# A change to a kernel

A Trainium2 kernel in raw Bass. Each change is traced through the code before it is run; then its result is given, and at the end why.

## The kernel

This version passes the check below.

~~~python
from contextlib import ExitStack
import concourse.bass as bass
from concourse import mybir
F32 = mybir.dt.float32
F32R = mybir.dt.float32r
ALU = mybir.AluOpType
ACT = mybir.ActivationFunctionType
AX_X = mybir.AxisListType.X
P = 128
BANK = 512
RANKS = (8, 16, 32, 64)
def adaln_ffn(nc, x, layer0, layer12, b2, kernels, bias_k, wag, b, bt, gate_b, out):
    NB, C, H = x.shape
    O = b.shape[0]
    R = bt.shape[0]
    E = gate_b.shape[0]
    K = bias_k.shape[0]
    HID = layer0.shape[0]
    T = NB * C // P
    KC = H // P
    PAIRS = KC // 2
    RE = R + E
    NCOL = O + RE
    BANKS = 3
    CB = NCOL // BANKS
    UNROLL = 4
    ROW_BH, ROW_BL = 64, 96
    LAST_BANKS = (2, 0, 1)
    K_TRANSPOSE, K_LORA = 2, 4
    W_POOL = (0, 1, 3, 5, 7)
    assert P == 2 * C and HID == P and NB == C and KC == 8
    assert layer0.shape[1] == NB + HID + 1 and layer12.shape[1] == HID + K + 1 and wag.shape[1] == NCOL
    assert NCOL % (2 * BANKS) == 0 and CB <= BANK and O > (BANKS - 1) * CB
    assert len(RANKS) == E and RANKS[-1] == R == C and T % UNROLL == 0 and T * K <= BANK
    x_t = x.rearrange("(t b) c h -> t (b c) h", b=2)
    out_t = out.rearrange("(t b) c h -> t (b c) h", b=2)
    with ExitStack() as ctx:
        def sb(name, shape, dt=F32):
            return ctx.enter_context(nc.sbuf_tensor(name, shape, dt))
        def sem(name):
            return ctx.enter_context(nc.semaphore(name))
        xin = sb("xin", [P, UNROLL, H])
        wraw = sb("wraw", [P, KC, NCOL])
        ysum = wraw[:, 0:2, 0:H]
        xh = sb("xh", [P, 2, H], F32R)
        xl = sb("xl", [P, 2, H], F32R)
        bias_lo = sb("bias_lo", [P, 2, 2, P])
        hb = sb("hb", [P, 2, 2 * P])
        hh = sb("hh", [P, 2, KC, P], F32R)
        hl = sb("hl", [P, 2, KC, P], F32R)
        wth = sb("wth", [P, KC, NCOL], F32R)
        wtl = sb("wtl", [P, KC, NCOL], F32R)
        bt_h = sb("bt_h", [P, O], F32R)
        bt_l = sb("bt_l", [P, O], F32R)
        aggb = sb("aggb", [P, T, P])
        ident = sb("ident", [P, P])
        kern = sb("kern", [P, C, K])
        attp = sb("attp", [P, T, K])
        prod = sb("prod", [P, C, K])
        aggw = sb("aggw", [P, C])
        bd = sb("bd", [P, 2, 2 * P], F32R)
        gbias = sb("gbias", [P, RE])
        u = sb("u", [P, RE])
        pmax = sb("pmax", [P, E])
        um = sb("um", [P, R])
        usplit = sb("usplit", [P, 2 * R])
        ut_hl = sb("ut_hl", [P, P], F32R)
        ut_h1 = sb("ut_h1", [P, P], F32R)
        cw0 = sb("cw0", [P, NB + HID + 1])
        condt, w0, b0_col = cw0[:, 0:NB], cw0[:, NB:NB + HID], cw0[:, NB + HID:]
        cw12 = sb("cw12", [P, HID + K + 1])
        w1, w2, b1_col = cw12[:, 0:HID], cw12[:, HID:HID + K], cw12[:, HID + K:]
        b2r = sb("b2r", [NB, K])
        bk = sb("bk", [K, C])
        h1t = sb("h1t", [P, NB])
        h2t = sb("h2t", [P, NB])
        logit = sb("logit", [NB, K])
        expo = sb("expo", [NB, K])
        att = sb("att", [NB, K])
        sm = sb("sm", [NB, 4])
        warm = sb("warm", [1, 2])
        attt = sb("attt", [K, NB])
        aggbn = sb("aggbn", [NB, C])
        own = sb("own", [NB, 2, T])
        attd = sb("attd", [NB, 2 * T, K])
        ones = sb("ones", [NB, P])
        attbk = sb("attbk", [K, 4, C])
        own0 = sb("own0", [NB, 2, C])
        bt_raw = sb("bt_raw", [P, O])
        brow = sb("brow", [P, O])
        agg_scratch = nc.dram_tensor("agg_scratch", [NB, C], F32, kind="Internal").ap()
        p_out = ctx.enter_context(nc.psum_tensor("p_out", [P, 2, BANKS, BANK], F32))
        p_mix = ctx.enter_context(nc.psum_tensor("p_mix", [P, 2, BANK], F32))
        ps_h1 = p_out[:, 1, 0, 0:NB]
        ps_h2 = p_out[:, 1, 1, 0:NB]
        ps_logit = p_out[0:NB, 1, 0, P:P + K]
        ps_attp0 = p_out[:, 1, 1, P:P + K]
        ps_attt = p_out[0:K, 1, 2, 0:NB]
        ps_aggb0 = p_out[:, 1, 0, 2 * P:2 * P + 4 * C]
        ps_attp = p_out[:, 1, 1, 2 * P:2 * P + T * K]
        ps_aggbn = p_out[0:NB, 1, 2, P:P + C]
        s_ident = sem("s_ident")
        s_clear = sem("s_clear")
        s_cond0_in = sem("s_cond0_in")
        s_cond1_in = sem("s_cond1_in")
        s_cond2_in = sem("s_cond2_in")
        s_kern_in = sem("s_kern_in")
        s_bk_in = sem("s_bk_in")
        s_w_in = [sem(f"s_w_in{i}") for i in range(KC)]
        s_lora_in = sem("s_lora_in")
        s_gate_in = sem("s_gate_in")
        s_x_in = [sem(f"s_x_in{i}") for i in range(UNROLL)]
        s_stored = [sem(f"s_stored{i}") for i in range(2)]
        s_aggb_out = sem("s_aggb_out")
        s_aggb_in = sem("s_aggb_in")
        s_aggb0 = sem("s_aggb0")
        s_xl0 = sem("s_xl0")
        s_cond_mm = sem("s_cond_mm")
        s_gelu = sem("s_gelu")
        s_sm = sem("s_sm")
        s_exp = sem("s_exp")
        s_att = sem("s_att")
        s_attt = sem("s_attt")
        s_attd = sem("s_attd")
        s_attbk = sem("s_attbk")
        s_aggbn = sem("s_aggbn")
        s_attp = sem("s_attp")
        s_wt_hi = sem("s_wt_hi")
        s_wt_lo = sem("s_wt_lo")
        s_wt_pool = sem("s_wt_pool")
        s_bt_hi = sem("s_bt_hi")
        s_bt_lo = sem("s_bt_lo")
        s_prod = sem("s_prod")
        s_aggw = sem("s_aggw")
        s_xh = sem("s_xh")
        s_bdh = sem("s_bdh")
        s_xl = sem("s_xl")
        s_mix = sem("s_mix")
        s_bias = sem("s_bias")
        s_hb = sem("s_hb")
        s_hh = sem("s_hh")
        s_hl = sem("s_hl")
        s_main = sem("s_main")
        s_chain = sem("s_chain")
        s_um = sem("s_um")
        s_ut = sem("s_ut")
        s_utc = sem("s_utc")
        s_lora = sem("s_lora")
        s_y = sem("s_y")
        CHAIN = 4
        block = ctx.enter_context(nc.Block())
        def follows(i, j, n):
            return not isinstance(i, int) or i * UNROLL + j >= n
        def run(engine, step, first):
            for t in range(1, first):
                step(0, t)
            loops = (T - 2 - first) // UNROLL
            with engine.Fori(0, loops) as i:
                for j in range(first, first + UNROLL):
                    step(i, j)
            for t in range(first + loops * UNROLL, T - 1):
                step(t // UNROLL, t % UNROLL)
        def splits(i, j):
            return not isinstance(i, int) or i * UNROLL + j + 2 < T
        def bank_columns(n):
            return slice(n * CB, min((n + 1) * CB, O))
        @block.sync
        def _(sp):
            sp.dma_start(cw0[:, :], layer0).then_inc(s_cond0_in, 16)
            sp.dma_start(xin[:, 0, :], x_t[0]).then_inc(s_x_in[0], 16)
            sp.dma_start(b2r[:, :], b2.partition_broadcast(NB)).then_inc(s_cond2_in, 16)
            for h in (slice(0, C), slice(C, P)):
                sp.dma_start(kern[h, :, :], kernels).then_inc(s_kern_in, 16)
            sp.dma_start(bk[:, :], bias_k).then_inc(s_bk_in, 16)
            for k in range(KC):
                sp.dma_start(wraw[:, k, :], wag[k * P:(k + 1) * P, :]).then_inc(s_w_in[k], 16)
                if k == 2:
                    sp.dma_start(xin[:, 1, :], x_t[1]).then_inc(s_x_in[1], 16)
            sp.wait_ge(s_aggbn, 1)
            sp.dma_start(agg_scratch, aggbn[:, :]).then_inc(s_aggb_out, 16)
            sp.dma_start(xin[:, 2, :], x_t[2]).then_inc(s_x_in[2], 16)
            for h in (slice(0, R), slice(R, P)):
                sp.dma_start(bt_raw[h, :], bt).then_inc(s_lora_in, 16)
            sp.wait_ge(s_clear, 4)
            for r in (ROW_BH, ROW_BL):
                sp.dma_start(brow[r:r + 1, :], b.rearrange("(a o) -> a o", a=1)).then_inc(s_lora_in, 16)
            sp.dma_start(gbias[:, R:RE], gate_b.partition_broadcast(P)).then_inc(s_gate_in, 16)
            sp.wait_ge(s_aggb_out, 16)
            sp.dma_start(aggb[:, 2:, :].rearrange("p t n -> p (t n)"),
                         agg_scratch[4:, :].rearrange("b c -> (b c)").partition_broadcast(P)).then_inc(s_aggb_in, 16)
            sp.dma_start(xin[:, 3, :], x_t[3]).then_inc(s_x_in[3], 16)
            def store(i, j):
                sp.wait_ge(s_y, i * UNROLL + (j + 1))
                sp.dma_start(out_t[i * UNROLL + j], ysum[:, j % 2, :]).then_inc(s_stored[j % 2], 16)
            with sp.Fori(0, T // UNROLL - 1) as i:
                for j in range(UNROLL):
                    store(i, j)
                    sp.dma_start(xin[:, j, :], x_t[i * UNROLL + (j + UNROLL)]).then_inc(s_x_in[j], 16)
            for j in range(UNROLL - 1):
                store(T // UNROLL - 1, j)
            for m, n in enumerate(LAST_BANKS):
                cols = bank_columns(n)
                sp.wait_ge(s_y, T + m)
                sp.dma_start(out_t[T - 1][:, cols], ysum[:, (T - 1) % 2, cols]).then_inc(s_stored[(T - 1) % 2], 16)
            sp.wait_ge(s_stored[0], 16 * T // 2)
            sp.wait_ge(s_stored[1], 16 * (T // 2 + BANKS - 1))
        @block.gpsimd
        def _(pool):
            nc.gpsimd.memset(ident[:, :], 0.0).then_inc(s_ident, 1)
            nc.gpsimd.memset(own[:, :, :], 0.0).then_inc(s_ident, 1)
            nc.gpsimd.memset(own0[:, :, :], 0.0).then_inc(s_ident, 1)
            pool.wait_ge(s_ident, 3)
            nc.gpsimd.affine_select(out=ident[:, :], in_=ident[:, :], compare_op=ALU.not_equal, fill=1.0, base=0,
                                    pattern=[[-1, P]], channel_multiplier=1).then_inc(s_ident, 1)
            nc.gpsimd.affine_select(out=own[:, :, :], in_=own[:, :, :], compare_op=ALU.not_equal, fill=1.0, base=0,
                                    pattern=[[-1, 2], [-2, T]], channel_multiplier=1).then_inc(s_ident, 1)
            nc.gpsimd.affine_select(out=own0[:, :, :], in_=own0[:, :, :], compare_op=ALU.not_equal, fill=1.0, base=0,
                                    pattern=[[-1, 2], [0, C]], channel_multiplier=1).then_inc(s_ident, 1)
            nc.gpsimd.memset(gbias[:, :], 0.0).then_inc(s_clear, 1)
            nc.gpsimd.memset(brow[:, :], 0.0).then_inc(s_clear, 1)
            nc.gpsimd.memset(bd[:, :, :].bitcast(F32), 0.0).then_inc(s_clear, 1)
            nc.gpsimd.memset(ut_h1[:, :].bitcast(F32), 1.0).then_inc(s_clear, 1)
            def x_lo(t):
                pool.wait_ge(s_xh, t + 1)
                nc.gpsimd.tensor_tensor(xl[:, t % 2, :], xin[:, t, :], xh[:, t % 2, :].bitcast(F32),
                                        ALU.subtract).then_inc(s_xl0, 1)
            def w_lo(k):
                pool.wait_ge(s_wt_hi, k + 1)
                nc.gpsimd.tensor_tensor(wtl[:, k, :], wraw[:, k, :], wth[:, k, :].bitcast(F32),
                                        ALU.subtract).then_inc(s_wt_pool, 1)
            x_lo(0)
            pool.wait_ge(s_ident, 6)
            pool.wait_ge(s_att, 1)
            nc.gpsimd.tensor_tensor(attd[:, :, :],
                                    own[:, :, :].rearrange("p d t -> p (d t)").unsqueeze(2).broadcast_to([NB, 2 * T, K]),
                                    att[:, :].unsqueeze(1).broadcast_to([NB, 2 * T, K]), ALU.mult).then_inc(s_attd, 1)
            w_lo(W_POOL[0])
            w_lo(W_POOL[1])
            x_lo(1)
            for k in W_POOL[2:]:
                w_lo(k)
            x_lo(2)
        @block.scalar
        def _(act):
            act.wait_ge(s_sm, 1)
            nc.scalar.activation(warm[:, 1:2], warm[:, 0:1], ACT.Gelu)
            act.dma_start(cw12[:, :], layer12).then_inc(s_cond1_in, 16)
            def w_hi(k):
                act.wait_ge(s_w_in[k], 16)
                nc.scalar.activation(wth[:, k, :], wraw[:, k, :], ACT.Copy).then_inc(s_wt_hi, 1)
            def x_hi(i, j):
                act.wait_ge(s_x_in[j % UNROLL], i * 16 + 16 * (j // UNROLL + 1))
                if follows(i, j, 2):
                    act.wait_ge(s_mix, i * PAIRS * UNROLL + PAIRS * (j - 1))
                nc.scalar.activation(xh[:, j % 2, :], xin[:, j % UNROLL, :], ACT.Copy).then_inc(s_xh, 1)
            def bd_hi(i, j):
                act.wait_ge(s_aggw, i * UNROLL + (j + 1))
                nc.scalar.activation(bd[0:C, j % 2, 0:C], aggw[0:C, :], ACT.Copy)
                nc.scalar.activation(bd[C:P, j % 2, C:P], aggw[C:P, :], ACT.Copy).then_inc(s_bdh, 1)
            def hidden_hi(i, j, g):
                act.wait_ge(s_hb, i * PAIRS * UNROLL + (PAIRS * j + g + 1))
                if g == 0 and follows(i, j, 2):
                    act.wait_ge(s_main, i * UNROLL + (j - 1))
                dst = hh[:, j % 2, 2 * g:2 * g + 2, :].rearrange("p k n -> p (k n)")
                nc.scalar.activation(dst, hb[:, g % 2, :], ACT.Copy).then_inc(s_hh, 1)
            def u_transposed(i, j):
                act.wait_ge(s_ut, i * UNROLL + (j + 1))
                if follows(i, j, 1):
                    act.wait_ge(s_lora, i * UNROLL + j)
                src = p_mix[:, 0, 0:P]
                nc.scalar.activation(ut_hl[:, :], src, ACT.Copy)
                nc.scalar.activation(ut_h1[0:R, :], src[0:R, :], ACT.Copy).then_inc(s_utc, 1)
            act.wait_ge(s_cond0_in, 16)
            act.wait_ge(s_cond_mm, 1)
            nc.scalar.activation(h1t[:, :], ps_h1, ACT.Gelu, bias=b0_col).then_inc(s_gelu, 1)
            act.wait_ge(s_cond1_in, 16)
            act.wait_ge(s_cond_mm, 2)
            nc.scalar.activation(h2t[:, :], ps_h2, ACT.Gelu, bias=b1_col).then_inc(s_gelu, 1)
            nc.scalar.activation(warm[:, 1:2], warm[:, 0:1], ACT.Exp)
            act.wait_ge(s_sm, 4)
            nc.scalar.activation(expo[:, :], logit[:, :], ACT.Exp, bias=sm[:, 1:2],
                                 accum_out=sm[:, 2:3]).then_inc(s_exp, 1)
            w_hi(0)
            w_hi(1)
            act.wait_ge(s_clear, 4)
            bd_hi(0, 0)
            w_hi(2)
            hidden_hi(0, 0, 0)
            hidden_hi(0, 0, 1)
            act.wait_ge(s_xh, 1)
            x_hi(0, 1)
            hidden_hi(0, 0, 2)
            hidden_hi(0, 0, 3)
            w_hi(3)
            w_hi(4)
            bd_hi(0, 1)
            for k in range(5, KC):
                w_hi(k)
            x_hi(0, 2)
            for g in range(PAIRS):
                hidden_hi(0, 1, g)
                if g == 1:
                    bd_hi(0, 2)
            act.wait_ge(s_lora_in, 16 * 4)
            nc.scalar.activation(bt_h[:, :], bt_raw[:, :], ACT.Copy).then_inc(s_bt_hi, 1)
            nc.scalar.activation(bt_l[R:P, :], brow[R:P, :], ACT.Copy).then_inc(s_bt_hi, 1)
            def step(i, j):
                hidden_hi(i, j + 1, 0)
                u_transposed(i, j - 1)
                if splits(i, j):
                    x_hi(i, j + 2)
                    bd_hi(i, j + 2)
                for g in range(1, PAIRS):
                    hidden_hi(i, j + 1, g)
            run(act, step, 2)
            u_transposed(0, T - 2)
            u_transposed(0, T - 1)
        @block.vector
        def _(dve):
            def w_lo(k):
                dve.wait_ge(s_wt_hi, k + 1)
                nc.vector.tensor_tensor(wtl[:, k, :], wraw[:, k, :], wth[:, k, :].bitcast(F32),
                                        ALU.subtract).then_inc(s_wt_lo, 1)
            def mixing_weights(i, j, weights=None):
                t = i * UNROLL + j
                weights = attp[:, t, :] if weights is None else weights
                nc.vector.tensor_tensor(prod[:, :, :], kern[:, :, :], weights.unsqueeze(1).broadcast_to([P, C, K]),
                                        ALU.mult).then_inc(s_prod, 1)
                dve.wait_ge(s_prod, t + 1)
                nc.vector.reduce_sum(aggw[:, :], prod[:, :, :], AX_X).then_inc(s_aggw, 1)
            def bd_lo(i, j):
                dve.wait_ge(s_bdh, i * UNROLL + (j + 1))
                for h in (slice(0, C), slice(C, P)):
                    last = nc.vector.tensor_tensor(bd[h, j % 2, P + h.start:P + h.stop], aggw[h, :],
                                                   bd[h, j % 2, h].bitcast(F32), ALU.subtract)
                last.then_inc(s_xl, 1)
            def x_lo(i, j):
                dve.wait_ge(s_xh, i * UNROLL + (j + 1))
                nc.vector.tensor_tensor(xl[:, j % 2, :], xin[:, j % UNROLL, :], xh[:, j % 2, :].bitcast(F32),
                                        ALU.subtract)
            def hidden(i, j, g):
                done = i * PAIRS * UNROLL + (PAIRS * j + g + 1)
                dve.wait_ge(s_mix, done)
                bias = aggb[:, i * UNROLL + j, :].unsqueeze(1).broadcast_to([P, 2, P])
                pair = p_mix[:, g % 2, :].rearrange("p (k a n) -> p a k n", k=2, a=2)
                nc.vector.tensor_tensor(bias_lo[:, g % 2, :, :], pair[:, 1], bias, ALU.add).then_inc(s_bias, 1)
                dve.wait_ge(s_bias, done)
                nc.vector.tensor_tensor(hb[:, g % 2, :].rearrange("p (k n) -> p k n", k=2), pair[:, 0],
                                        bias_lo[:, g % 2, :, :], ALU.add).then_inc(s_hb, 1)
            def hidden_lo(i, j, g):
                dve.wait_ge(s_hh, i * PAIRS * UNROLL + (PAIRS * j + g + 1))
                hs = hh[:, j % 2, 2 * g:2 * g + 2, :].rearrange("p k n -> p (k n)")
                ls = hl[:, j % 2, 2 * g:2 * g + 2, :].rearrange("p k n -> p (k n)")
                nc.vector.tensor_tensor(ls, hb[:, g % 2, :], hs.bitcast(F32), ALU.subtract).then_inc(s_hl, 1)
            def residual(i, j):
                dve.wait_ge(s_lora, i * UNROLL + (j + 1))
                if follows(i, j, 2):
                    dve.wait_ge(s_stored[j % 2], i * 16 * (UNROLL // 2) + 16 * (j // 2))
                full = (BANKS - 1) * CB
                nc.vector.tensor_tensor(ysum[:, j % 2, 0:full].rearrange("p (a n) -> p a n", n=CB),
                                        p_out[:, j % 2, 0:BANKS - 1, 0:CB],
                                        xin[:, j % UNROLL, 0:full].rearrange("p (a n) -> p a n", n=CB), ALU.add)
                nc.vector.tensor_tensor(ysum[:, j % 2, full:O], p_out[:, j % 2, BANKS - 1, 0:O - full],
                                        xin[:, j % UNROLL, full:O], ALU.add).then_inc(s_y, 1)
            def last_residual():
                q, slot = (T - 1) % 2, (T - 1) % UNROLL
                dve.wait_ge(s_stored[q], 16 * (T // 2 - 1))
                for m, n in enumerate(LAST_BANKS):
                    cols = bank_columns(n)
                    dve.wait_ge(s_lora, T + m)
                    nc.vector.tensor_tensor(ysum[:, q, cols], p_out[:, q, n, 0:cols.stop - cols.start],
                                            xin[:, slot, cols], ALU.add).then_inc(s_y, 1)
            def route(i, j):
                done = i * CHAIN * UNROLL + CHAIN * j
                dve.wait_ge(s_main, i * UNROLL + (j + 1))
                nc.vector.tensor_tensor(u[:, :], p_out[:, j % 2, BANKS - 1, CB - RE:CB], gbias[:, :],
                                        ALU.add).then_inc(s_chain, 1)
                dve.wait_ge(s_chain, done + 1)
                for e in range(1, E):
                    last = nc.vector.reduce_max(pmax[:, e:e + 1], u[:, R:R + e + 1], AX_X)
                last.then_inc(s_chain, 1)
                dve.wait_ge(s_chain, done + 2)
                nc.vector.tensor_copy(um[:, 0:RANKS[0]], u[:, 0:RANKS[0]])
                for e in range(1, E):
                    cols = slice(RANKS[e - 1], RANKS[e])
                    before = u[:, R:R + 1] if e == 1 else pmax[:, e - 1:e]
                    last = nc.vector.scalar_tensor_tensor(
                        out=um[:, cols], in0=before.broadcast_to([P, RANKS[e] - RANKS[e - 1]]),
                        scalar=pmax[:, E - 1:E], in1=u[:, cols], op0=ALU.is_lt, op1=ALU.mult)
                last.then_inc(s_chain, 1)
                dve.wait_ge(s_chain, done + 3)
                if follows(i, j, 1):
                    dve.wait_ge(s_ut, i * UNROLL + j)
                nc.vector.tensor_copy(usplit[:, 0:R].bitcast(F32R), um[:, :]).then_inc(s_chain, 1)
                dve.wait_ge(s_chain, done + 4)
                nc.vector.tensor_tensor(usplit[:, R:2 * R], um[:, :], usplit[:, 0:R], ALU.subtract).then_inc(s_um, 1)
            nc.vector.memset(warm[:, :], 0.0).then_inc(s_sm, 1)
            nc.vector.memset(ones[:, :], 1.0)
            dve.wait_ge(s_x_in[0], 16)
            nc.vector.tensor_copy(xh[:, 0, :], xin[:, 0, :]).then_inc(s_xh, 1)
            dve.wait_ge(s_cond2_in, 16)
            dve.wait_ge(s_cond_mm, 3)
            nc.vector.tensor_tensor(logit[:, :], ps_logit, b2r[:, :], ALU.add).then_inc(s_sm, 1)
            dve.wait_ge(s_sm, 2)
            nc.vector.reduce_max(sm[:, 0:1], logit[:, :], AX_X).then_inc(s_sm, 1)
            dve.wait_ge(s_sm, 3)
            nc.vector.tensor_scalar_mul(sm[:, 1:2], sm[:, 0:1], -1.0).then_inc(s_sm, 1)
            dve.wait_ge(s_exp, 1)
            nc.vector.reciprocal(sm[:, 3:4], sm[:, 2:3]).then_inc(s_sm, 1)
            dve.wait_ge(s_sm, 5)
            nc.vector.tensor_scalar(att[:, :], expo[:, :], sm[:, 3:4], None, ALU.mult).then_inc(s_att, 1)
            dve.wait_ge(s_kern_in, 16 * 2)
            dve.wait_ge(s_cond_mm, 4)
            mixing_weights(0, 0, ps_attp0)
            dve.wait_ge(s_cond_mm, 5)
            dve.wait_ge(s_bk_in, 16)
            nc.vector.tensor_tensor(attbk[:, :, :], ps_attt[:, 0:4].unsqueeze(2).broadcast_to([K, 4, C]),
                                    bk[:, :].unsqueeze(1).broadcast_to([K, 4, C]), ALU.mult).then_inc(s_attbk, 1)
            nc.vector.tensor_copy(attt[:, :], ps_attt).then_inc(s_attt, 1)
            bd_lo(0, 0)
            dve.wait_ge(s_cond_mm, 6)
            nc.vector.tensor_copy(aggb[:, 0:2, :].rearrange("p t n -> p (t n)"), ps_aggb0).then_inc(s_aggb0, 1)
            dve.wait_ge(s_aggb0, 1)
            hidden(0, 0, 0)
            hidden(0, 0, 1)
            hidden_lo(0, 0, 0)
            hidden_lo(0, 0, 1)
            hidden(0, 0, 2)
            hidden(0, 0, 3)
            dve.wait_ge(s_cond_mm, 7)
            nc.vector.tensor_copy(aggbn[:, :], ps_aggbn).then_inc(s_aggbn, 1)
            hidden_lo(0, 0, 2)
            hidden_lo(0, 0, 3)
            w_lo(2)
            dve.wait_ge(s_cond_mm, 8)
            nc.vector.tensor_copy(attp[:, :, :].rearrange("p t k -> p (t k)"), ps_attp).then_inc(s_attp, 1)
            dve.wait_ge(s_attp, 1)
            mixing_weights(0, 1)
            w_lo(4)
            bd_lo(0, 1)
            w_lo(6)
            hidden(0, 1, 0)
            hidden(0, 1, 1)
            hidden_lo(0, 1, 0)
            mixing_weights(0, 2)
            hidden_lo(0, 1, 1)
            hidden(0, 1, 2)
            hidden(0, 1, 3)
            bd_lo(0, 2)
            hidden_lo(0, 1, 2)
            hidden_lo(0, 1, 3)
            dve.wait_ge(s_bt_hi, 1)
            nc.vector.tensor_tensor(bt_l[0:R, :], bt_raw[0:R, :], bt_h[0:R, :].bitcast(F32),
                                    ALU.subtract).then_inc(s_bt_lo, 1)
            dve.wait_ge(s_bt_hi, 2)
            nc.vector.tensor_tensor(bt_l[ROW_BL:ROW_BL + 1, :], brow[ROW_BL:ROW_BL + 1, :],
                                    bt_l[ROW_BL:ROW_BL + 1, :].bitcast(F32), ALU.subtract).then_inc(s_bt_lo, 1)
            dve.wait_ge(s_gate_in, 16)
            dve.wait_ge(s_aggb_in, 16)
            def step(i, j):
                route(i, j - 1)
                hidden(i, j + 1, 0)
                if splits(i, j):
                    mixing_weights(i, j + 2)
                hidden_lo(i, j + 1, 0)
                hidden(i, j + 1, 1)
                if splits(i, j):
                    x_lo(i, j + 2)
                    bd_lo(i, j + 2)
                hidden_lo(i, j + 1, 1)
                hidden(i, j + 1, 2)
                residual(i, j - 1)
                hidden_lo(i, j + 1, 2)
                hidden(i, j + 1, 3)
                hidden_lo(i, j + 1, 3)
            run(dve, step, 3)
            route(0, T - 2)
            residual(0, T - 2)
            route(0, T - 1)
            last_residual()
        @block.tensor
        def _(pe):
            def mix(i, j, k):
                g, q = k // 2, j % 2
                if k == 0:
                    pe.wait_ge(s_xl, i * UNROLL + (j + 1))
                if k == 0 and not follows(i, j, 3):
                    pe.wait_ge(s_xl0, j + 1)
                if k % 2 == 0 and (g >= 2 or follows(i, j, 1)):
                    pe.wait_ge(s_hb, i * PAIRS * UNROLL + (PAIRS * j + g - 1))
                if k == 4 and follows(i, j, 2):
                    pe.wait_ge(s_utc, i * UNROLL + (j - 1))
                cols = slice(k * P, (k + 1) * P)
                at = k % 2 * 2 * P
                nc.tensor.matmul(p_mix[:, g % 2, at:at + 2 * P], xh[:, q, cols], bd[:, q, :], start=True, stop=False)
                last = nc.tensor.matmul(p_mix[:, g % 2, at:at + P], xl[:, q, cols], bd[:, q, 0:P],
                                        start=False, stop=True)
                if k % 2 == 1:
                    last.then_inc(s_mix, 1)
            def main(i, j, k, bank_range=range(BANKS)):
                q = j % 2
                for m, (h, w) in enumerate(((hh, wth), (hh, wtl), (hl, wth))):
                    for n in bank_range:
                        last = nc.tensor.matmul(p_out[:, q, n, 0:CB], h[:, q, k, :], w[:, k, n * CB:(n + 1) * CB],
                                                start=k == 0 and m == 0, stop=k == KC - 1 and m == 2)
                if k == KC - 1 and BANKS - 1 in bank_range:
                    last.then_inc(s_main, 1)
            def transpose_u(i, j):
                pe.wait_ge(s_um, i * UNROLL + (j + 1))
                nc.tensor.transpose(p_mix[:, 0, 0:P], usplit[:, :], ident[:, :]).then_inc(s_ut, 1)
            def lora(i, j, bank_range=range(BANKS)):
                pe.wait_ge(s_utc, i * UNROLL + (j + 1))
                for n in bank_range:
                    cols = bank_columns(n)
                    o = p_out[:, j % 2, n, 0:cols.stop - cols.start]
                    nc.tensor.matmul(o, ut_hl[:, :], bt_h[:, cols], start=False, stop=False, skip_group_check=True)
                    last = nc.tensor.matmul(o, ut_h1[:, :], bt_l[:, cols], start=False, stop=True,
                                            skip_group_check=True)
                last.then_inc(s_lora, 1)
            pe.wait_ge(s_cond0_in, 16)
            nc.tensor.matmul(ps_h1, w0, condt, start=True, stop=True).then_inc(s_cond_mm, 1)
            pe.wait_ge(s_gelu, 1)
            pe.wait_ge(s_cond1_in, 16)
            nc.tensor.matmul(ps_h2, w1, h1t[:, :], start=True, stop=True).then_inc(s_cond_mm, 1)
            pe.wait_ge(s_gelu, 2)
            nc.tensor.matmul(ps_logit, h2t[:, :], w2, start=True, stop=True).then_inc(s_cond_mm, 1)
            pe.wait_ge(s_ident, 6)
            pe.wait_ge(s_att, 1)
            nc.tensor.matmul(ps_attp0, own0[:, :, :].rearrange("b d c -> b (d c)"), att[:, :],
                             start=True, stop=True).then_inc(s_cond_mm, 1)
            nc.tensor.transpose(ps_attt, att[:, :], ident[0:NB, 0:NB]).then_inc(s_cond_mm, 1)
            pe.wait_ge(s_attbk, 1)
            nc.tensor.matmul(ps_aggb0, ones[0:K, :], attbk[:, :, :].rearrange("k b c -> k (b c)"),
                             start=True, stop=True).then_inc(s_cond_mm, 1)
            for k in range(KC // 2):
                mix(0, 0, k)
            pe.wait_ge(s_attt, 1)
            nc.tensor.matmul(ps_aggbn, attt[:, :], bk[:, :], start=True, stop=True).then_inc(s_cond_mm, 1)
            pe.wait_ge(s_attd, 1)
            for d in range(2):
                last = nc.tensor.matmul(ps_attp[d * C:(d + 1) * C, :], ones[:, 0:C],
                                        attd[:, d * T:(d + 1) * T, :].rearrange("b t k -> b (t k)"),
                                        start=True, stop=True)
            last.then_inc(s_cond_mm, 1)
            for k in range(KC):
                if k < 2:
                    mix(0, 0, KC // 2 + 2 * k)
                    mix(0, 0, KC // 2 + 2 * k + 1)
                if k >= KC // 2:
                    mix(0, 1, 2 * k - KC)
                    mix(0, 1, 2 * k - KC + 1)
                if k % 2 == 0:
                    pe.wait_ge(s_hl, k // 2 + 1)
                pe.wait_ge(s_wt_hi, k + 1)
                if k in W_POOL:
                    pe.wait_ge(s_wt_pool, W_POOL.index(k) + 1)
                else:
                    pe.wait_ge(s_wt_lo, k + 1 - sum(c < k for c in W_POOL))
                main(0, 0, k)
            pe.wait_ge(s_aggbn, 1)
            pe.wait_ge(s_attp, 1)
            def step(i, j):
                for k in range(KC):
                    mix(i, j + 1, k)
                    if k % 2 == 0:
                        pe.wait_ge(s_hl, i * PAIRS * UNROLL + (PAIRS * j + k // 2 + 1))
                    if k == 0 and follows(i, j, 2):
                        pe.wait_ge(s_y, i * UNROLL + (j - 1))
                    main(i, j, k)
                    if k == K_TRANSPOSE:
                        pe.wait_ge(s_hb, i * PAIRS * UNROLL + (PAIRS * j + PAIRS + 1))
                        transpose_u(i, j - 1)
                    if k == K_LORA and not follows(i, j, 2):
                        pe.wait_ge(s_bt_lo, 2)
                    if k == K_LORA:
                        lora(i, j - 1)
            run(pe, step, 2)
            pe.wait_ge(s_y, T - 2)
            for m, n in enumerate(LAST_BANKS):
                for k in range(KC):
                    if m == 0 and k % 2 == 0:
                        pe.wait_ge(s_hl, PAIRS * (T - 1) + k // 2 + 1)
                    main(0, T - 1, k, (n,))
                if m == 0:
                    transpose_u(0, T - 2)
                if m == 1:
                    lora(0, T - 2)
            pe.wait_ge(s_utc, T - 1)
            transpose_u(0, T - 1)
            for n in LAST_BANKS:
                lora(0, T - 1, (n,))
def kernel(**inputs):
    import numpy as np
    import concourse.bacc as bacc
    from concourse.bass_utils import run_bass_kernel_spmd
    layer = {name: inputs[f"L0_cond_{name}"] for name in ("W0", "b0", "W1", "b1", "W2", "b2", "weight", "bias_k")}
    ffn = {name: inputs[f"L0_ffn_{name}"] for name in ("W", "b", "A", "B", "gate_w", "gate_b")}
    laid_out = {
        "x": inputs["x"],
        "layer0": np.concatenate([inputs["cond_128"].T, layer["W0"], layer["b0"][:, None]], axis=1),
        "layer12": np.concatenate([layer["W1"], layer["W2"], layer["b1"][:, None]], axis=1),
        "b2": layer["b2"],
        "kernels": np.transpose(layer["weight"][..., 0], (2, 1, 0)),
        "bias_k": layer["bias_k"],
        "wag": np.concatenate([ffn["W"].T, ffn["A"].T, ffn["gate_w"].T], axis=1),
        "b": ffn["b"],
        "bt": ffn["B"].T,
        "gate_b": ffn["gate_b"],
    }
    nc = bacc.Bacc("TRN2", target_bir_lowering=False, num_devices=1)
    arrays, args = {}, []
    for name, a in laid_out.items():
        a = np.ascontiguousarray(a)
        arrays[f"in_{name}"] = a
        args.append(nc.dram_tensor(f"in_{name}", a.shape, mybir.dt.from_np(a.dtype), kind="ExternalInput").ap())
    shape = inputs["x"].shape
    args.append(nc.dram_tensor("out_0", shape, F32, kind="ExternalOutput").ap())
    adaln_ffn(nc, *args)
    result = run_bass_kernel_spmd(nc, [arrays], core_ids=[0])
    return result.results[0]["out_0"]
~~~

## The check

Each version is built for the chip and then run in the instruction-level simulator with its race detector on. The run must end, and the outputs must be finite and agree with the reference within bounds. A version can fail by a data race, a semaphore race, a deadlock, NaN or inf, wrong values, a read of memory that it has not written, or a refusal by the build. The simulator fills memory that was never written with NaN and refuses most reads of bytes that still belong to an earlier tile.

## Change 1, to the kernel above

~~~diff
--- before.py
+++ after.py
@@ -96,7 +96,7 @@
         ps_logit = p_out[0:NB, 1, 0, P:P + K]
         ps_attp0 = p_out[:, 1, 1, P:P + K]
         ps_attt = p_out[0:K, 1, 2, 0:NB]
-        ps_aggb0 = p_out[:, 1, 0, 2 * P:2 * P + 4 * C]
+        ps_aggb = (p_out[:, 1, 0, 2 * P:3 * P], p_out[:, 1, 1, 3 * P:4 * P])
         ps_attp = p_out[:, 1, 1, 2 * P:2 * P + T * K]
         ps_aggbn = p_out[0:NB, 1, 2, P:P + C]
         s_ident = sem("s_ident")
@@ -174,10 +174,11 @@
             sp.dma_start(bk[:, :], bias_k).then_inc(s_bk_in, 16)
             for k in range(KC):
                 sp.dma_start(wraw[:, k, :], wag[k * P:(k + 1) * P, :]).then_inc(s_w_in[k], 16)
-                if k == 2:
+                if k == 4:
                     sp.dma_start(xin[:, 1, :], x_t[1]).then_inc(s_x_in[1], 16)
-            sp.wait_ge(s_aggbn, 1)
-            sp.dma_start(agg_scratch, aggbn[:, :]).then_inc(s_aggb_out, 16)
+                if k == 5:
+                    sp.wait_ge(s_aggbn, 1)
+                    sp.dma_start(agg_scratch, aggbn[:, :]).then_inc(s_aggb_out, 16)
             sp.dma_start(xin[:, 2, :], x_t[2]).then_inc(s_x_in[2], 16)
             for h in (slice(0, R), slice(R, P)):
                 sp.dma_start(bt_raw[h, :], bt).then_inc(s_lora_in, 16)
@@ -236,10 +237,17 @@
                                     att[:, :].unsqueeze(1).broadcast_to([NB, 2 * T, K]), ALU.mult).then_inc(s_attd, 1)
             w_lo(W_POOL[0])
             w_lo(W_POOL[1])
+            w_lo(W_POOL[2])
             x_lo(1)
-            for k in W_POOL[2:]:
-                w_lo(k)
+            w_lo(W_POOL[3])
+            w_lo(W_POOL[4])
             x_lo(2)
+            pool.wait_ge(s_bt_hi, 1)
+            nc.gpsimd.tensor_tensor(bt_l[0:R, :], bt_raw[0:R, :], bt_h[0:R, :].bitcast(F32),
+                                    ALU.subtract).then_inc(s_bt_lo, 1)
+            pool.wait_ge(s_bt_hi, 2)
+            nc.gpsimd.tensor_tensor(bt_l[ROW_BL:ROW_BL + 1, :], brow[ROW_BL:ROW_BL + 1, :],
+                                    bt_l[ROW_BL:ROW_BL + 1, :].bitcast(F32), ALU.subtract).then_inc(s_bt_lo, 1)
         @block.scalar
         def _(act):
             act.wait_ge(s_sm, 1)
@@ -281,29 +289,31 @@
             nc.scalar.activation(expo[:, :], logit[:, :], ACT.Exp, bias=sm[:, 1:2],
                                  accum_out=sm[:, 2:3]).then_inc(s_exp, 1)
             w_hi(0)
-            w_hi(1)
             act.wait_ge(s_clear, 4)
             bd_hi(0, 0)
+            w_hi(1)
             w_hi(2)
             hidden_hi(0, 0, 0)
             hidden_hi(0, 0, 1)
+            w_hi(3)
+            w_hi(4)
+            hidden_hi(0, 0, 2)
             act.wait_ge(s_xh, 1)
             x_hi(0, 1)
-            hidden_hi(0, 0, 2)
             hidden_hi(0, 0, 3)
-            w_hi(3)
-            w_hi(4)
+            w_hi(5)
+            w_hi(6)
             bd_hi(0, 1)
-            for k in range(5, KC):
-                w_hi(k)
+            w_hi(7)
             x_hi(0, 2)
-            for g in range(PAIRS):
-                hidden_hi(0, 1, g)
-                if g == 1:
-                    bd_hi(0, 2)
+            hidden_hi(0, 1, 0)
+            hidden_hi(0, 1, 1)
+            bd_hi(0, 2)
             act.wait_ge(s_lora_in, 16 * 4)
             nc.scalar.activation(bt_h[:, :], bt_raw[:, :], ACT.Copy).then_inc(s_bt_hi, 1)
+            hidden_hi(0, 1, 2)
             nc.scalar.activation(bt_l[R:P, :], brow[R:P, :], ACT.Copy).then_inc(s_bt_hi, 1)
+            hidden_hi(0, 1, 3)
             def step(i, j):
                 hidden_hi(i, j + 1, 0)
                 u_transposed(i, j - 1)
@@ -419,26 +429,28 @@
             nc.vector.tensor_copy(attt[:, :], ps_attt).then_inc(s_attt, 1)
             bd_lo(0, 0)
             dve.wait_ge(s_cond_mm, 6)
-            nc.vector.tensor_copy(aggb[:, 0:2, :].rearrange("p t n -> p (t n)"), ps_aggb0).then_inc(s_aggb0, 1)
+            nc.vector.tensor_copy(aggb[:, 0, :], ps_aggb[0]).then_inc(s_aggb0, 1)
             dve.wait_ge(s_aggb0, 1)
             hidden(0, 0, 0)
             hidden(0, 0, 1)
             hidden_lo(0, 0, 0)
             hidden_lo(0, 0, 1)
+            dve.wait_ge(s_cond_mm, 7)
+            nc.vector.tensor_copy(aggbn[:, :], ps_aggbn).then_inc(s_aggbn, 1)
+            w_lo(2)
             hidden(0, 0, 2)
             hidden(0, 0, 3)
-            dve.wait_ge(s_cond_mm, 7)
-            nc.vector.tensor_copy(aggbn[:, :], ps_aggbn).then_inc(s_aggbn, 1)
             hidden_lo(0, 0, 2)
             hidden_lo(0, 0, 3)
-            w_lo(2)
-            dve.wait_ge(s_cond_mm, 8)
+            dve.wait_ge(s_cond_mm, 9)
             nc.vector.tensor_copy(attp[:, :, :].rearrange("p t k -> p (t k)"), ps_attp).then_inc(s_attp, 1)
+            nc.vector.tensor_copy(aggb[:, 1, :], ps_aggb[1]).then_inc(s_aggb0, 1)
             dve.wait_ge(s_attp, 1)
             mixing_weights(0, 1)
             w_lo(4)
             bd_lo(0, 1)
             w_lo(6)
+            dve.wait_ge(s_aggb0, 2)
             hidden(0, 1, 0)
             hidden(0, 1, 1)
             hidden_lo(0, 1, 0)
@@ -449,16 +461,11 @@
             bd_lo(0, 2)
             hidden_lo(0, 1, 2)
             hidden_lo(0, 1, 3)
-            dve.wait_ge(s_bt_hi, 1)
-            nc.vector.tensor_tensor(bt_l[0:R, :], bt_raw[0:R, :], bt_h[0:R, :].bitcast(F32),
-                                    ALU.subtract).then_inc(s_bt_lo, 1)
-            dve.wait_ge(s_bt_hi, 2)
-            nc.vector.tensor_tensor(bt_l[ROW_BL:ROW_BL + 1, :], brow[ROW_BL:ROW_BL + 1, :],
-                                    bt_l[ROW_BL:ROW_BL + 1, :].bitcast(F32), ALU.subtract).then_inc(s_bt_lo, 1)
             dve.wait_ge(s_gate_in, 16)
-            dve.wait_ge(s_aggb_in, 16)
             def step(i, j):
                 route(i, j - 1)
+                if not follows(i, j, 2):
+                    dve.wait_ge(s_aggb_in, 16)
                 hidden(i, j + 1, 0)
                 if splits(i, j):
                     mixing_weights(i, j + 2)
@@ -530,25 +537,27 @@
                              start=True, stop=True).then_inc(s_cond_mm, 1)
             nc.tensor.transpose(ps_attt, att[:, :], ident[0:NB, 0:NB]).then_inc(s_cond_mm, 1)
             pe.wait_ge(s_attbk, 1)
-            nc.tensor.matmul(ps_aggb0, ones[0:K, :], attbk[:, :, :].rearrange("k b c -> k (b c)"),
-                             start=True, stop=True).then_inc(s_cond_mm, 1)
-            for k in range(KC // 2):
-                mix(0, 0, k)
-            pe.wait_ge(s_attt, 1)
-            nc.tensor.matmul(ps_aggbn, attt[:, :], bk[:, :], start=True, stop=True).then_inc(s_cond_mm, 1)
+            for d in range(2):
+                nc.tensor.matmul(ps_aggb[d], ones[0:K, :],
+                                 attbk[:, 2 * d:2 * d + 2, :].rearrange("k b c -> k (b c)"),
+                                 start=True, stop=True).then_inc(s_cond_mm, 1)
+                if d == 0:
+                    for k in range(KC // 2):
+                        mix(0, 0, k)
+                    pe.wait_ge(s_attt, 1)
+                    nc.tensor.matmul(ps_aggbn, attt[:, :], bk[:, :], start=True, stop=True).then_inc(s_cond_mm, 1)
             pe.wait_ge(s_attd, 1)
             for d in range(2):
                 last = nc.tensor.matmul(ps_attp[d * C:(d + 1) * C, :], ones[:, 0:C],
                                         attd[:, d * T:(d + 1) * T, :].rearrange("b t k -> b (t k)"),
                                         start=True, stop=True)
             last.then_inc(s_cond_mm, 1)
+            for k in range(KC // 2, KC):
+                mix(0, 0, k)
             for k in range(KC):
-                if k < 2:
-                    mix(0, 0, KC // 2 + 2 * k)
-                    mix(0, 0, KC // 2 + 2 * k + 1)
-                if k >= KC // 2:
-                    mix(0, 1, 2 * k - KC)
-                    mix(0, 1, 2 * k - KC + 1)
+                if k > KC // 2:
+                    mix(0, 1, 2 * (k - KC // 2 - 1))
+                    mix(0, 1, 2 * (k - KC // 2 - 1) + 1)
                 if k % 2 == 0:
                     pe.wait_ge(s_hl, k // 2 + 1)
                 pe.wait_ge(s_wt_hi, k + 1)
@@ -557,6 +566,9 @@
                 else:
                     pe.wait_ge(s_wt_lo, k + 1 - sum(c < k for c in W_POOL))
                 main(0, 0, k)
+            mix(0, 1, KC - 2)
+            mix(0, 1, KC - 1)
+            pe.wait_ge(s_aggb0, 2)
             pe.wait_ge(s_aggbn, 1)
             pe.wait_ge(s_attp, 1)
             def step(i, j):
~~~

### Trace

1. Hunks in order.
- H1: `ps_aggb0` becomes `ps_aggb`: p_out[:,1] bank 0 columns 256:384, and bank 1 columns 384:512.
- H2 (SP): the x_t[1] load moves to k==4; the `s_aggbn` wait and the agg_scratch store move to k==5.
- H3 (Pool): order w_lo 0,1,3, x_lo(1), w_lo 5,7, x_lo(2); the two `bt_l` subtracts arrive (s_bt_hi, s_bt_lo).
- H4 (ACT): prologue reordered (s_w_in, s_wt_hi, s_hb, s_xh, s_aggw, s_bt_hi).
- H5 (DVE): aggb copy split in two, s_aggb0 reaches 2; aggbn copy earlier at s_cond_mm 7; attp copy at 9.
- H6 (DVE): bt_l subtracts removed; `s_aggb_in` wait moves into step.
- H7 (PE): two aggb matmuls, s_cond_mm renumbered; mix(0,0,4..7) before main; mix(0,1,*) at k>4.
- H8 (PE): mix(0,1,6), mix(0,1,7), wait s_aggb0>=2.

2. Shapes. C=64, NB=64, T=32, H=1024, PAIRS=4. Each aggb matmul has moving attbk[:,2d:2d+2,:], 128 columns, matching the 128-column destinations. Bank 1 holds ps_h2 0:64, ps_attp0 128:128+K, ps_attp 256:256+32K, ps_aggb[1] 384:512. Do ps_attp and ps_aggb[1] overlap? Only if K>4. K is not printed; the remaining assert allows K up to 16. K≤4 is the value that makes the layout disjoint.

3. s_cond_mm counts on PE: h1=1, h2=2, logit=3, attp0=4, attt=5, aggb[0]=6, aggbn=7 (inside d==0), aggb[1]=8, attp=9. DVE waits 6 for aggb[0], 7 for aggbn, 9 for attp and aggb[1]. Matmuls complete in program order, per the Trainium skill, TensorE: Matmul & The Clock Gate, so 9 covers 8. The numbering agrees.

4. PSUM bank ordering of the new accesses.
- Bank 0: aggb[0] write follows `pe.wait_ge(s_attbk, 1)`, which follows DVE's logit read through the s_sm chain. DVE copy after 6. Next PE write to bank 0 of slot 1 is main(0,1), after `pe.wait_ge(s_aggb0, 2)`.
- Bank 1: the last DVE read before aggb[1] is `prod` from ps_attp0, waited on by s_prod before attbk is issued; PE waits s_attbk. ACT's ps_h2 read is behind s_gelu 2. Both DVE copies wait 9, after all bank-1 writes. main(0,1) waits s_aggb0 2 and s_attp 1.
- Bank 2: ps_aggbn write after s_attt 1, and s_attbk for the other ps_attt reader; DVE copy at 7; PE waits s_aggbn before step.
start=True clears bits, not data, so with K≤4 aggb[1] survives the attp matmuls. No conflict found.

5. Does SP's wait at k==5 close a cycle? SP has issued w0..w5 and x1 before it. s_aggbn needs DVE hidden(0,0,0/1) (s_mix 2 from mix(0,0,0..3), needing bd_lo(0,0) and x_lo(0)), hidden_lo(0,0,0/1) (s_hh 2), and count 7. Of the w loads, ACT before hidden_hi(0,0,1) needs only w0, w1, w2; it also waits s_aggw 1. None needs w6 or w7. The wait is met.

6. Prologue progress.
- DVE w_lo(2) needs s_wt_hi 3: w_hi(2) comes early.
- hidden(0,0,2/3) need s_mix 3, 4: mix(0,0,4..7) need s_hb 1, 2, given; PE first needs s_attd, which Pool gives after s_att.
- ACT w_hi 3,4, hidden_hi(0,0,2), x_hi(0,1), hidden_hi(0,0,3), w_hi 5,6, then bd_hi(0,1) waits s_aggw 2. DVE gives it after hidden_lo(0,0,3) (s_hh 4, already given) and count 9.
- PE main(0,0,k): k=0..4 need s_hl ≤3, s_wt_hi 5, s_wt_pool 1..3, s_wt_lo 1, 2. w_lo(4) follows mixing_weights(0,1). Met.
- k=5: mix(0,1,0) needs s_xl 2 (bd_lo(0,1) after s_bdh 2), s_xl0 2 (Pool x_lo(1) after w_lo(3) and s_xh 2), s_hb 3. k=5 wants s_wt_pool 4: w_lo(5) after s_wt_hi 6.
- k=6: mix(0,1,2) needs s_hb 4; s_wt_lo 3 from w_lo(6), needing s_wt_hi 7, given before bd_hi(0,1).
- k=7: mix(0,1,4) needs s_hb 5: hidden(0,1,0) needs s_mix 5 and s_aggb0 2. s_wt_pool 5 needs w_hi(7), which follows bd_hi(0,1) and needs w7, loaded after aggbn.
- mix(0,1,6) needs s_hb 6 from hidden(0,1,1), s_mix 6.
- ACT x_hi(0,2) needs s_mix 4 and x2; hidden_hi(0,1,0/1); bd_hi(0,2) needs s_aggw 3, from DVE after hidden_lo(0,1,0) (s_hh 5). bt_h waits s_lora_in 64, issued by SP after s_clear 4. DVE hidden(0,1,3) needs s_mix 8, reached without any ACT work after w_hi(7). No cycle.

7. Overwrite hazards.
- hb slot 0 by hidden(0,0,2): earlier readers are hidden_hi(0,0,0) (DVE waited s_hh 2) and hidden_lo(0,0,0) on DVE, with the s_bias wait between. Same pattern for tile 1.
- aggw by mixing(0,1): bd_hi(0,0) covered by s_bdh 1. mixing(0,2) follows bd_lo(0,1) and its s_bdh 2 wait.
- bd slot 0 by bd_hi(0,2): x_hi(0,2) earlier waited s_mix 4. xl slot 0 by Pool x_lo(2): s_xh 3 carries s_mix 4 and x2.
- s_xh 2 stays unambiguous: `act.wait_ge(s_xh, 1)` still precedes x_hi(0,1).
- p_mix slots: each even-k mix keeps its s_hb wait, counts 3,4,5,6 for tile 1.

8. aggb. aggb[:,1] is written by DVE and read by hidden(0,1,0) after `dve.wait_ge(s_aggb0, 2)`. Both increments come from DVE, the second after the wait for 1. aggb[:,2:] is DMA-written. run(dve, step, 3) calls step(0,1): follows(0,1,2) is False, so it waits `s_aggb_in` 16 before hidden(0,2,0), the first reader of tile 2. step(0,2) and the loop follow on the same queue. The DMA range is disjoint from columns 0:2.

9. bt_l on Pool. Operands bt_raw, bt_h, brow, bt_l are all SBUF, legal for GpSimd; Pool already writes F32R xl and wtl. Rows 0:64 wait s_bt_hi 1 (bt_h written, s_lora_in 64 behind it). Row 96 waits s_bt_hi 2, ACT's write of rows 64:128; start partition 96 is a quadrant start, and both inputs start there. brow is covered by the DMA wait and s_clear. The Trainium skill, GPSIMD Engine Reference, warns that consecutive Pool instructions do not order the cores; the two subtracts touch disjoint bt_l rows and neither reads the other's output. ACT's rows 64:128 are disjoint from Pool's 0:64. PE's first lora waits `s_bt_lo` 2, needing both increments. Removed with the DVE block: waits s_bt_hi 1, 2. Did DVE rely on them? ysum aliases wraw[:,0:2]; residual(0,0) waits s_lora 1, after main(0,0), which waited all w_hi and w_lo. bt_raw and brow are not touched by DVE. Nothing lost.

10. Step(0,1) on PE: mix(0,2,0) needs s_xl 3 and s_xl0 3 (Pool x_lo(2), before the bt work), s_hb 7; main(0,1,0) needs s_hl 5. Available. The loop bodies and tail counts are unchanged.

11. No race, cycle or unwritten read was found. The riskiest new access is the ps_aggb[1] read in bank 1, closed by `dve.wait_ge(s_cond_mm, 9)` before it and `pe.wait_ge(s_aggb0, 2)` after it, with the unprinted K as the remaining risk. The forecast is a pass.

Verdict before the run: it passes the check (chance of passing: 80 in 100).

### Result

The version failed with a data race.

~~~text
RaceCondition: Serialization hazard (Pool instruction with Q7 core 6 reading SBUF partitions 96-111 then Pool instruction with Q7 core 0 reading SBUF partitions 96-111): the earlier instruction is Pool instruction #24 and engine Pool is only synchronized with Pool instructions through #22 when the current instruction issues; two Q7 cores both reading, or both writing, the same 16 SBUF partitions at the same time can corrupt data and hang the Pool engine (seen on trn2 hardware). Make the Pool engine wait for the earlier instruction's completion before it issues the current one.
Earlier instruction:
I-197 :  PL TensorTensor wait:S[s_xh]>=3 out=[dt.float32r@xl_set:[[2048, 128], [1, 1024]]] in=[dt.float32@xin_set+2048:[[4096, 128], [1, 1024]], dt.float32@xh_set:[[2048, 128], [1, 1024]]] op=AluOpType.subtract  update:S[s_xl0]++1
Current instruction:
I-201 :  PL TensorTensor wait:S[s_bt_hi]>=2 out=[dt.float32r@bt_l_set+98304:[[1024, 1], [1, 1024]]] in=[dt.float32@brow_set+98304:[[1024, 1], [1, 1024]], dt.float32@bt_l_set+98304:[[1024, 1], [1, 1024]]] op=AluOpType.subtract  update:S[s_bt_lo]++1
~~~

## Trying a fix

The message sets Pool instruction #24, `x_lo(2)` (I-197, `s_xh` 3), against I-201, the `bt_l` subtract on `ROW_BL` = 96. Cores count from the start partition: in `x_lo(2)` core 6 serves 96-111, but in I-201, which starts at 96, core 0 does. Core 0 may arrive while core 6 still reads. `s_bt_hi` 2 proves Pool work only through #22. The change set this off by moving the row subtract from DVE to Pool. Step 9 compared data only, not cores. Needed is a wait for completion of `x_lo(2)`, the third `s_xl0` increment, before I-201. It belongs just before the row subtract: the subtract on rows 0:64 starts at partition 0, so each core keeps its own partitions, as in every other Pool instruction.

~~~diff
--- before.py
+++ after.py
@@ -246,4 +246,5 @@
             nc.gpsimd.tensor_tensor(bt_l[0:R, :], bt_raw[0:R, :], bt_h[0:R, :].bitcast(F32),
                                     ALU.subtract).then_inc(s_bt_lo, 1)
+            pool.wait_ge(s_xl0, 3)
             pool.wait_ge(s_bt_hi, 2)
             nc.gpsimd.tensor_tensor(bt_l[ROW_BL:ROW_BL + 1, :], brow[ROW_BL:ROW_BL + 1, :],
~~~

Only `x_lo(0)`, `x_lo(1)` and `x_lo(2)` raise `s_xl0`, all earlier on Pool, so 3 is reachable and proves #24 complete; no cycle arises. The intervening subtract touches only rows 0:64 of `bt_l`, on cores 0 to 3, away from 96-111. No Pool instruction follows I-201. The remaining risk is a hidden fault in the reordered prologue or the unprinted `K`; neither shows in the recount of waits, so a pass is likely. Chance of passing: 88 in 100.

The patched version passed the check.

The pass shows that with the wait for `x_lo(2)` the check finds no further fault; no run on a chip is shown. The patch cures the fault: core 6 has completed its share before core 0 touches row 96. The wait also covers `w_lo(7)`, which `s_bt_hi` 2 does not reach either, because core 6 takes its share of `w_lo(7)` before that of `x_lo(2)`. It gives up only the overlap of the row subtract with the end of `x_lo(2)`; both subtracts stay on Pool.

## Why change 1 failed

The deciding rule comes from the message: two Q7 cores must not both read, or both write, the same 16 partitions at once, even in different tensors. Before the change, every Pool instruction started at partition 0, so one core always served one group in queue order, and the row subtract ran on DVE. The message reports corruption and hangs seen on trn2; no chip run of this kernel is shown.

The trace in hindsight. Step 9 went wrong in what it left out. Its sentence "the two subtracts touch disjoint bt_l rows and neither reads the other's output" is true, but does not settle the matter. The step cited the warning that Pool instructions do not order the cores, then tested only shared bytes and only the adjacent pair. It never set the row-96 subtract against `x_lo(2)`, two instructions earlier and still unwaited.

"Start partition 96 is a quadrant start" checked legality and did not ask which core serves that row. The printed code also showed how far `s_bt_hi` 2 reaches: through `s_hb` 7 and `s_mix` 7 to `mix(0, 1, 5)`, which PE issues after `s_wt_pool` 4, so to `w_lo(5)`. PE first waits `s_xl0` 3 in `mix(0, 2, 0)`, later than that.

Step 11 therefore forecast a pass with a race still open, and named the wrong riskiest access; the `ps_aggb[1]` lines stand unchanged in the patched version. The counts in steps 3 and 8 hold.

To carry over. When an instruction moves to Pool, work out from the start partition of each operand which core serves each 16-partition group. Where another Pool instruction, earlier or later, has a different core on the same group, both reading or both writing it, whatever the tensor, check that a wait or an explicit drain covers the completion of the earlier one. Where the same core serves the group in both, this rule asks for no wait. Trace which Pool instruction an indirect wait really reaches.
